# A change to a kernel

A Trainium2 kernel in raw Bass. Each change is traced through the code before it is run; then its result is given, and at the end why.

## The inputs

From the reference program:

~~~python
kernel_name = 'mk_cond_seq_d1_seqx_r2_45b632'
~~~

The reference program's inputs, by name, type and shape:

~~~text
x: float32 [2, 2048, 512]
cond_1024: float32 [2, 512]
L0_cond_Wqkv: float32 [512, 1536]
L0_cond_Wproj: float32 [512, 512]
L0_cond_bproj: float32 [512]
L0_cond_W1: float32 [512, 2048]
L0_cond_b1: float32 [2048]
L0_cond_W2: float32 [2048, 512]
L0_cond_b2: float32 [512]
L0_cond_g1: float32 [512]
L0_cond_be1: float32 [512]
L0_cond_g2: float32 [512]
L0_cond_be2: float32 [512]
L0_cond_Wada: float32 [512, 3072]
L0_cond_bada: float32 [3072]
~~~

## The kernel

This version passes the check below. Parts that the changes do not touch are left out, as marked.

~~~python
from collections import namedtuple
from contextlib import ExitStack
import concourse.bass as bass
from concourse import mybir
F32 = mybir.dt.float32
F32R = mybir.dt.float32r
BF16 = mybir.dt.bfloat16
ACT = mybir.ActivationFunctionType
ALU = mybir.AluOpType
AX = mybir.AxisListType
P = 128
BATCH, SEQ, D = 2, 2048, 512
HEADS, HD = 16, 32
HID = 4 * D
TOK = BATCH * SEQ
KT = D // P
HT = HID // P
CH = 512
NCH = TOK // CH
TT = CH // P
GH = P // HD
NG = BATCH * HEADS // GH
KEYT = SEQ // P
QC = SEQ // CH
SCALE = float(HD) ** -0.5
EPS = 1e-5
NEG = -1e30
LOWEST = -3e38
V_BADA, V_G1, V_BE1, V_G2, V_BE2, V_B1 = 0, 24, 28, 32, 36, 40
V_ROWS = 56
M_SHA, M_SCA, M_GTA, M_SHM, M_SCM, M_GTM = 0, 4, 8, 12, 16, 20
def raw(ap):
    return ap.bitcast(F32)
def terms(a_hi, a_lo, b_hi, b_lo):
    return ((a_hi, b_hi), (a_lo, b_hi), (a_hi, b_lo))
def await_count(eng, carrier, sem, value):
    eng.wait_ge(sem, value)
    eng.sem_inc(carrier, 1)
Stage = namedtuple("Stage", "sync gpsimd scalar vector tensor")
class Common:
    def __init__(self, nc, ctx):
        self.sems = ctx
        def sb(name, shape, dt=F32):
            return ctx.enter_context(nc.sbuf_tensor(name, shape, dt))
        def dram(name, shape):
            return nc.dram_tensor(name, shape, F32, kind="Internal").ap()
        self.ident = sb("ident", [P, P])
        self.mask_row = sb("mask_row", [P, CH], BF16)
        self.ones = sb("ones", [P, P])
        self.vcol = sb("vcol", [P, V_ROWS])
        self.cond_t = sb("cond_t", [P, KT, BATCH])
        self.mod = sb("mod", [P, BATCH, 24])
        self.aff1 = sb("aff1", [P, BATCH, 2, KT])
        self.aff2 = sb("aff2", [P, BATCH, 2, KT])
        self.qk = dram("qk_scratch", (2, 2, D, TOK))
        self.v = dram("v_scratch", (TOK, D))
        self.m = dram("m_scratch", (QC, 2, GH * CH))
        self.o = dram("o_scratch", (NG, P, SEQ))
        self.x2 = dram("x2_scratch", (TOK, D))
        self.xm2 = dram("xm2_scratch", (D, TOK))
        self.gates = dram("gate_scratch", (2 * BATCH * KT, P))
        self.o_stored = [ctx.enter_context(nc.semaphore(f"b_o_stored{u}")) for u in range(2)]
        self.x0_loaded = ctx.enter_context(nc.semaphore("b_x0_loaded"))
        self.x1_loaded = ctx.enter_context(nc.semaphore("b_x1_loaded"))
        self.o_loaded = [ctx.enter_context(nc.semaphore(f"b_o_loaded{n}")) for n in range(3)]
        self.o_hi_ready = ctx.enter_context(nc.semaphore("b_o_hi_ready"))
        self.o_lo_ready = ctx.enter_context(nc.semaphore("b_o_lo_ready"))
        self.xb_ready = ctx.enter_context(nc.semaphore("b_x_with_bias_ready"))
        self.x2_ready = ctx.enter_context(nc.semaphore("b_x2_ready"))
        with ExitStack() as staged:
            self.xn = staged.enter_context(nc.sbuf_tensor("xn", [P, TT, D], F32))
            self.y32 = staged.enter_context(nc.sbuf_tensor("y32", [P, 2, CH], F32))
        self.gate = sb("gate", [P, 2, BATCH, D])
        self.gbias = sb("gbias", [P, BATCH, D])
class Early:
    MROW = GH * TT
    def __init__(self, nc, ctx):
        def sb(name, shape, dt=F32):
            return ctx.enter_context(nc.sbuf_tensor(name, shape, dt))
        def over(*parts):
            with ExitStack() as staged:
                return [staged.enter_context(nc.sbuf_tensor(name, shape, dt)) for name, shape, dt in parts]
        self.w_raw, self.ada, _, self.st_v, self.xs = over(
            ("w_raw", [P, KT, 3 * D], F32), ("ada", [P, KT, 2 * D], F32), ("rest_of_qx", [P, 4 * CH], F32),
# ... lines 85 to 96 stand in the diff
        self.v_sb = sb("v_sb0", [P, KEYT, P])
        self.q_st = sb("q_st", [P, 2, GH, CH], F32R)
        self.part = sb("part", [P, 2, self.MROW, QC])
        self.mcol = sb("mcol", [P, 2, self.MROW])
        self.m_hi = sb("m_hi", [self.MROW, 2, P], F32R)
        self.m_lo = sb("m_lo", [self.MROW, 2, P], F32R)
        self.v_stored = ctx.enter_context(nc.semaphore("a_v_stored"))
class Sums:
    def __init__(self, plan, pooled):
        self.plan, self.pooled = plan, pooled
        self.adds, self.released, done = [], [], 0
        for s, (pos, kt) in enumerate(plan.steps):
            chosen = pooled[plan.order[pos]]
            if kt not in chosen:
                self.released.append(done)
            elif kt == chosen[0]:
                self.released.append(done + 1)
            else:
                done += 1
                self.adds.append(s)
                self.released.append(done)
        self.NA = done
    def direct(self, s):
        pos, kt = self.plan.steps[s]
        return kt not in self.pooled[self.plan.order[pos]]
    def first_direct(self, s):
        pos, _ = self.plan.steps[s]
        return self.direct(s) and not any(self.direct(r) for r in range(s) if self.plan.steps[r][0] == pos)
    def first_add(self, s):
        pos, kt = self.plan.steps[s]
        return kt == self.pooled[self.plan.order[pos]][1]
    def added(self, pos):
        return self.pooled[self.plan.order[pos]] != ()
class Plan:
    POOLED = {3: (0, 1, 2, 3, 4, 5, 6, 8, 9, 10, 12, 13), 2: (0, 1, 2, 3, 4, 5, 6, 8, 9), 1: (0, 1, 2, 4, 5), 0: ()}
    POOLED_LAST = {3: (0, 1, 2, 4, 5, 6, 8, 9, 10, 12), 2: (0, 1, 4, 7), 1: (), 0: ()}
    def __init__(self):
        self.order = list(range(QC))[::-1]
        self.steps = [(pos, kt) for pos, c in enumerate(self.order) for kt in range((c + 1) * TT)]
        self.NS = len(self.steps)
        self.NB = self.NS // 2
        self.last = [self.steps.index((pos, (c + 1) * TT - 1)) for pos, c in enumerate(self.order)]
        self.last_block = [s // 2 for s in self.last]
        LATER, LAST, HELD, PROJECT = 3, 14, 8, 17
        self.batch = [[(pos, h, t, kc, min(CH, (c * TT + t + 1) * P - kc * CH))
                       for h in range(GH) for t in range(TT) for kc in range(c + 1)[::-1]]
                      for pos, c in enumerate(self.order)]
        longest, shortest, LEAD, SHARE = self.batch[0], self.batch[QC - 1], 8, 5
        mixed = shortest[:LEAD]
        for n, it in enumerate(shortest[LEAD:]):
            mixed += longest[SHARE * n:SHARE * (n + 1)] + [it]
        end = len(mixed)
        mixed += longest[end - len(shortest):]
        mixed.insert(end + LATER, QC - 1)
        work = []
        for pos, found in ((1, self.batch[1]), (2, self.batch[2]), (QC - 1, mixed)):
            work += [*found[:LATER], pos - 1, *found[LATER:]]
        self.sums = {True: Sums(self, self.POOLED), False: Sums(self, self.POOLED_LAST)}
        self.NA = self.sums[True].NA
        self.selects = [s for s in range(self.NS) if self.diagonal(s)]
# ... lines 157 to 159 left out
        weight = {b: self.load(b) for b in range(1, self.NB + 1)}
        span, total, spent, at, passed = sum(weight.values()), sum(price), 0, 0, 0
        self.items, self.items_at = [], {b: [] for b in weight}
        for t in range(FROM, FROM + self.NB):
            b = t if t >= 1 else t + self.NB
            passed += weight[b]
            while at < len(work) and ((spent + price[at] / 2) * span <= passed * total or t == FROM + self.NB - 1):
                self.items_at[b].append((t < 1, len(self.items)))
                self.items.append(work[at])
                spent += price[at]
                at += 1
# ... lines 171 to 180 left out
        self.tail, self.tail_at = self.items[:self.early + len(first)], {b: [] for b in range(1, self.NB + 2)}
# ... lines 182 to 184 left out
        at = 0
        for b in range(2, self.NB + 2):
            until = len(rest) * min(b - 1, LAST - 1) // (LAST - 1)
            found = rest[at:until]
            at = until
# ... lines 190 to 193 left out
            if b > self.NB:
# ... lines 195 to 211 left out
    def normed(self, b):
        return next((pos for pos in range(QC) if (self.last_block[pos] + 1) % self.NB + 1 == b), None)
# ... lines 214 to 235 left out
    def through(self, pos, more=True):
        return self.queue(more).index(self.batch[pos][-1]) + 1
# ... lines 238 to 246 left out
def phase_qkv(nc, K, E, L, x, cond, wada, bada, vecs, wqkv):
    with ExitStack() as ctx:
# ... lines 249 to 254 left out
        NT = 3 * D // P
# ... lines 256 to 258 left out
        w_hi = sb("w_hi", [P, KT, 3 * D], F32R)
        w_lo = sb("w_lo", [P, KT, 3 * D], F32R)
# ... lines 261 to 317 left out
        mx_ready = sem("a_mx_ready")
# ... lines 319 to 323 left out
        E.c_ready, E.acc_ready, E.acc_free, E.mx_ready, E.mx_free = c_ready, acc_ready, acc_free, mx_ready, mx_free
        held = sem("a_wait_carrier")
        held_dve = sem("a_dve_wait_carrier")
        def part(w):
            return slice(w * D, (w + 1) * D)
# ... lines 329 to 337 left out
        def summed(n, j):
            start = sum(c for at, c in sums.items() if at < (n, j))
# ... lines 340 to 344 left out
        def opened(n, j):
            start = sum(c for at, c in count.items() if at < (n, j))
# ... lines 347 to 353 left out
        def sync(sp):
            def load_ada(n):
                cols = slice(n * D, (n + 1) * D)
# ... lines 357 to 365 left out
            for at, v in vecs:
                n = v.shape[0] // P
                sp.dma_start(vrow[at:at + n, :], v.rearrange("(t p) -> t p", p=P)).then_inc(v_loaded, 16)
# ... lines 369 to 382 left out
            for n in range(2, NCH):
# ... lines 384 to 388 left out
                if n == 2:
# ... lines 390 to 392 left out
                    for m in range(KT):
                        cols = slice(M0 * P + m * D, M0 * P + (m + 1) * D)
# ... lines 395 to 479 left out
        def vector(dve):
# ... lines 481 to 507 left out
            def norm(n, u):
                at = [2]
                def link_next(ins):
                    at[0] += 1
                    lk(n, at[0], ins)
# ... lines 513 to 588 left out
            def item(i):
# ... lines 590 to 594 left out
                if kc == L.order[pos]:
                    await_count(dve, held_dve, mx_ready, i + 1)
                    nc.vector.tensor_tensor_reduce(unused[:, bank(i), 0:w], src[:, 0:w], K.mask_row[:, CH - w:], 1.0, LOWEST,
                                                   ALU.add, ALU.max, most).then_inc(mx_free, 1)
                else:
                    dve.wait_ge(mx_ready, i + 1)
# ... lines 601 to 604 left out
            def turned(i, m):
                dve.wait_ge(mx_ready, i + 1)
# ... lines 607 to 644 left out
        def tensor(pe):
# ... lines 646 to 682 left out
            def body(n, u, more):
# ... lines 684 to 686 left out
                for j in range(0 if n else KT, NT):
                    if more and 0 <= j - ahead(n) < KT:
                        turn(n + 1, j - ahead(n))
                    pe.wait_ge(acc_free, NT * n + j + 1)
                    if j % KT == 0:
                        pe.wait_ge(w_split[j // KT], KT if j >= KT else 1)
                    for t in range(KT):
                        if j < 2 * KT:
                            cols = slice(j * P, (j + 1) * P)
                            ops = terms(w_hi[:, t, cols], w_lo[:, t, cols], xm_hi[:, u, t, :], xm_lo[:, u, t, :])
                        else:
                            cols = slice((j - 2 * KT) * P, (j - 2 * KT + 1) * P)
                            ops = terms(xm_hi[:, u, t, cols], xm_lo[:, u, t, cols], w_hi[:, t, 2 * D:], w_lo[:, t, 2 * D:])
                        for k, (a, b) in enumerate(ops):
                            ins = nc.tensor.matmul(acc[j % 4][:, :], a, b, start=(t == 0 and k == 0),
                                                   stop=(t == KT - 1 and k == 2))
                        if t == KT - 1:
                            ins.then_inc(acc_ready, 1)
                        for i in opened(n, j)[t:t + 1]:
                            item(i)
                        for at in modulated(n, j)[t:t + 1]:
                            modulation(*at)
                    if (n, j) == (QC, 3):
                        pe.wait_ge(small_dve, 3)
                        nc.tensor.transpose(misc[0:2 * BATCH * KT, 0:P], gcol[:, :, :, :].rearrange("p w b t -> p (w b t)"),
                                            K.ident[:, :]).then_inc(small_pe, 1)
            def modulation(m, part_of, b):
                if m == part_of == b == 0:
                    pe.wait_ge(mod_summed, KT * KT * BATCH)
                at = 2 * ((m * KT + part_of) * BATCH + b)
                ins = nc.tensor.matmul(misc[:, at:at + 2], mod_acc[:, m, b, part_of * P:(part_of + 1) * P], K.ones[:, 0:2],
                                       start=True, stop=True)
                if at == 2 * ((M1 - M0) * BATCH - 1):
                    ins.then_inc(small_pe, 1)
            def item(i):
                it, out = L.opening[i], mx[bank(i)]
                if last_user(i) >= 0:
                    pe.wait_ge(mx_free, last_user(i) + 1)
                if i == 0:
                    pe.wait_ge(small_dve, 4)
                if i == WIDE:
                    pe.wait_ge(tp_free, KT * NCH + 2)
                if isinstance(it, int):
                    pe.wait_ge(mcol_ready, 1)
                    nc.tensor.transpose(out[0:E.MROW, 0:P], E.mcol[:, 0, :], K.ident[:, :]).then_inc(mx_ready, 1)
                    return
                pos, h, t, kc, w = it
                if i in (0, len(L.batch[0])):
                    pe.wait_ge(qx_loaded[pos], 48)
                if pos == 0 and h == t == 0:
                    pe.wait_ge(k_loaded[kc], 48)
                nc.tensor.matmul(out[:, 0:w], E.qx_st[0:3 * HD, pos, h, t * P:(t + 1) * P],
                                 E.k_st[0:3 * HD, h, kc * CH:kc * CH + w], start=True, stop=True).then_inc(mx_ready, 1)
            for t in range(2):
                turn(0, t)
            all_chunks(body)
            for i in opened(NCH, 0):
                item(i)
        return Stage(sync, gpsimd, scalar, vector, tensor)
def phase_attention(nc, K, E, L, x, wproj, bproj):
    ROWS, MROWS = 3 * HD, 3 * HD + 2
# ... lines 748 to 754 stand in the diff
        def pb(name, shape):
            return ctx.enter_context(nc.psum_tensor(name, shape, F32))
        def sem(name):
            return K.sems.enter_context(nc.semaphore(name))
        k_st = [E.k_st, sb("k_st1", [P, GH, SEQ], F32R)]
        qx_st, q_st = E.qx_st, E.q_st
        v_sb = [E.v_sb, sb("v_sb1", [P, KEYT, P])]
        prob = sb("prob", [P, BUF, GH, CH])
        psum_k = sb("psum_k", [P, 2, GH, CH])
        o_raw = sb("o_raw", [P, 2, CH])
        o_sb = sb("o_sb", [P, 2, CH])
        r_turn = sb("r_turn", [P, CH // SQ, SQ])
        r_inv = sb("r_inv", [P, CH // SQ, 1])
        unused = sb("unused", [P, 2 * RING, CH], BF16)
        part, mcol, m_hi, m_lo = E.part, E.mcol, E.m_hi, E.m_lo
        st = [pb(f"st{i}", [P, CH]) for i in range(RING)]
        mx = [pb(f"mx{i}", [P, CH]) for i in range(RING)]
        o_ps = pb("o_ps", [P, CH])
        r_ps = pb("r_ps", [P, CH])
        ones_ready = sem("b_ones_ready")
        k_loaded = [[sem(f"b_k_loaded{u}{kc}") for kc in range(QC)] for u in range(2)]
        v_loaded = [sem(f"b_v_loaded{u}") for u in range(2)]
        q_loaded = [sem(f"b_q_loaded{u}") for u in range(2)]
        qx_loaded = [sem(f"b_qx_loaded{u}") for u in range(2)]
        m_ready = sem("b_m_ready")
        m_stored = sem("b_m_stored")
        mx_ready = sem("b_mx_ready")
        mx_free = sem("b_mx_free")
        mcol_ready = sem("b_mcol_ready")
        st_ready = sem("b_st_ready")
        exp_done = sem("b_exp_done")
        masked = sem("b_masked")
        pv_done = sem("b_pv_done")
        pool_added = sem("b_pool_added")
        r_ready = sem("b_r_ready")
        r_taken = sem("b_r_taken")
        r_inverted = sem("b_r_inverted")
        r_spread = sem("b_r_spread")
        o_copied = sem("b_o_copied")
        o_done = sem("b_o_done")
        o_stored = K.o_stored
        o_sb_free = sem("b_o_sb_free")
        p_loaded = sem("b_p_loaded")
        p_ready = sem("b_p_ready")
        p_hi_ready = sem("b_p_hi_ready")
        p_split = sem("b_p_split")
        gates_loaded = sem("b_gates_loaded")
        gbias_ready = sem("b_gbias_ready")
        o_loaded, o_hi_ready, o_lo_ready = K.o_loaded, K.o_hi_ready, K.o_lo_ready
        E.item_taken, E.o_copied, E.r_taken = mx_free, o_copied, r_taken
        held = sem("b_wait_carrier")
        held_dve = sem("b_dve_wait_carrier")
        held_pool = sem("b_pool_wait_carrier")
        def st_count(g, tiles):
            return GH * L.NS * g + tiles + 1
        def exp_count(g, tiles):
            return GH * L.NS * g + tiles + 1
        def pv_count(g, steps):
            return L.NS * g + steps + BUF
        def add_count(g, n):
# ... lines 815 to 821 left out
        def ready_count(g, n, more=True):
            return L.NR * g + L.readied[more][n]
        def before(i):
            return max(0, i - RING + 1)
        def per_group(eng, body):
            for g in range(NG):
                body(g, g % 2, g > 0, g < NG - 1)
        def sync(sp):
# ... lines 830 to 837 left out
                                 .rearrange("(h r) n -> r h n", r=HD)).then_inc(k_loaded[u][kc], 16)
            def load_queries(g, pos, dst, loaded):
                b, gg = place(g)
                for row, hl in enumerate((0, 0, 1)):
                    sp.dma_start(raw(dst[row * HD:(row + 1) * HD, pos % 2, :, :]),
                                 K.qk[0, hl, bass.ds(gg * P, P), bass.ds(b * SEQ + L.order[pos] * CH, CH)]
                                 .rearrange("(h r) n -> r h n", r=HD)).then_inc(loaded[pos % 2], 16)
            def load_qx(g, pos):
                load_queries(g, pos, qx_st, qx_loaded)
            def load_v(g, u):
                b, gg = place(g)
                sp.dma_start(v_sb[u][:, :, :],
                             K.v[bass.ds(b * SEQ, SEQ), bass.ds(gg * P, P)].rearrange("(t p) d -> p t d", p=P)).then_inc(v_loaded[u], 16)
            def load_m(pos):
                sp.dma_start(raw(q_st[ROWS:MROWS, pos % 2, :, :]),
                             K.m[pos, :, :].rearrange("a (h n) -> a h n", h=GH)).then_inc(q_loaded[pos % 2], 16)
            def store_m_load_q(g, pos):
                load_queries(g, pos, q_st, q_loaded)
                await_count(sp, held, m_ready, 2 * (QC * g + pos + 1))
                for hl, t in enumerate((m_hi, m_lo)):
                    sp.dma_start(K.m[pos, hl, :].rearrange("(r n) -> r n", n=P), raw(t[:, pos % 2, :])).then_inc(m_stored, 16)
                await_count(sp, held, m_stored, 32 * (QC * g + pos + 1) + 64)
                load_m(pos)
            def jobs_done(g, pos, more):
                await_count(sp, held, mx_ready, ready_count(g, L.through(pos, more), more))
            def steps_done(g, pos):
                await_count(sp, held, st_ready, st_count(g, GH * (L.last[pos] + 1)))
            def store_o(g, pos):
                await_count(sp, held, o_done, QC * g + pos + 1 + 2)
                c = L.order[pos]
                sp.dma_start(K.o[bass.ds(g, 1), :, c * CH:(c + 1) * CH].rearrange("g r n -> (g r) n"),
                             o_sb[:, pos % 2, :]).then_inc(o_stored[pos % 2], 16)
            def stored_o(g, pos):
                await_count(sp, held, o_stored[pos % 2], 16 * (2 * g + pos // 2 + 1))
                sp.sem_inc(o_sb_free, 1)
            sp.sem_inc(q_loaded[0], 64)
            sp.sem_inc(v_loaded[0], 16)
            for u in range(2):
                sp.sem_inc(qx_loaded[u], 48)
            for kc in range(QC):
                sp.sem_inc(k_loaded[0][kc], 48)
            sp.sem_inc(m_stored, 64 + 32)
            load_qx(0, 2)
            sp.wait_ge(E.v_ready, NCH)
            sp.dma_start(K.v[(NCH - 1) * CH:NCH * CH, :].rearrange("(t p) d -> p t d", p=P), E.last_v).then_inc(E.v_stored, 16)
            sp.wait_ge(E.v_stored, 16 * (NCH + 1))
            for half in range(2):
                sp.wait_ge(E.qk_stored[half], 32 * (NCH + 1))
            def body(g, u, after, more):
                if after:
                    last_o(g - 1)
                await_count(sp, held, st_ready, st_count(g, 0))
                if more:
                    for kc in range(QC)[::-1]:
                        load_k(g + 1, 1 - u, kc)
                await_count(sp, held, pv_done, pv_count(g, 0))
                if more:
                    load_v(g + 1, 1 - u)
                else:
                    load_projection()
# ... lines 898 to 915 stand in the diff
                steps_done(g, 1)
                store_m_load_q(g, 3)
                store_o(g, 1)
                stored_o(g, 1)
                if more:
                    jobs_done(g, 0, more)
                    load_qx(g + 1, 2)
                    steps_done(g, 2)
                    store_m_load_q(g + 1, 0)
                else:
                    steps_done(g, 2)
                    load_o(1)
                store_o(g, 2)
                stored_o(g, 2)
                if not more:
                    steps_done(g, QC - 1)
                    load_o(2)
                    load_x(1, K.x1_loaded)
                    store_o(g, QC - 1)
            def load_o(n):
                sp.dma_start(E.o_in[n][:, :, :], K.o[0:KT, :, n * CH:(n + 1) * CH].rearrange("g p n -> p g n")).then_inc(o_loaded[n], 16)
            def load_x(n, loaded):
                sp.dma_start(E.xs_c[n][:, :, :], x[n * CH:(n + 1) * CH, :].rearrange("(t p) d -> p t d", p=P)).then_inc(loaded, 16)
            def load_projection():
                sp.dma_start(E.p_raw[:, :, :], wproj.rearrange("(t p) n -> p t n", p=P)).then_inc(p_loaded, 16)
                sp.dma_start(K.gate[:, :, :, :].rearrange("p w b d -> p (w b d)"),
                             K.gates.rearrange("(a r) n -> a (r n)", a=1).broadcast_to([P, 2 * BATCH * D])).then_inc(gates_loaded, 16)
                for b in range(BATCH):
                    sp.dma_start(K.gbias[:, b, :], bproj.rearrange("(a n) -> a n", a=1).broadcast_to([P, D])).then_inc(gates_loaded, 16)
            def last_o(g):
                store_o(g, QC - 1)
                stored_o(g, QC - 1)
            per_group(nc.sync, body)
        def gpsimd(pool):
            pool.sem_inc(pool_added, L.NA)
            pool.wait_ge(E.acc_ready, 3 * KT * NCH + 1)
            nc.gpsimd.memset(raw(k_st[1][ROWS:MROWS, :, :]), 1.0).then_inc(ones_ready, 1)
            pool.wait_ge(ones_ready, 1)
            def select(g, s):
                n, m = L.selects.index(s), L.mid(s)
                await_count(pool, held_pool, exp_done, exp_count(g, GH * (s + 1)))
                tri = prob[:, s % BUF, :, m:m + P]
                nc.gpsimd.affine_select(out=tri, in_=tri, compare_op=ALU.is_ge, fill=0.0, base=0,
                                        pattern=[[0, GH], [1, P]], channel_multiplier=-1).then_inc(masked, 1)
            def add(g, s, more):
                n = L.sums[more].adds.index(s)
                pos, kt = L.steps[s]
                m = L.mid(s)
                dst = psum_k[:, pos % 2, :, m:]
                pool.wait_ge(exp_done, exp_count(g, GH * (s + 1)))
                if L.diagonal(s):
                    pool.wait_ge(masked, mask_count(g, L.selects.index(s) + 1))
                if L.sums[more].first_add(s):
                    pool.wait_ge(r_ready, r_count(g, 1 if pos == 2 else -1))
                    src = prob[:, (s - 1) % BUF, :, m:]
                else:
                    pool.wait_ge(pool_added, add_count(g, n))
                    src = dst
                nc.gpsimd.tensor_tensor(dst, src, prob[:, s % BUF, :, m:], ALU.add).then_inc(pool_added, 1)
            def body(g, u, after, more):
                for s in range(L.NS):
                    if s in L.selects:
                        select(g, s)
                    if s - 1 in L.sums[more].adds:
                        add(g, s - 1, more)
                    if not more and 0 <= s - FIRST_LOW < KT:
                        o_low(0, s - FIRST_LOW)
                if not more:
                    for t in range(KT):
                        o_low(1, t)
            def o_low(n, t):
                pool.wait_ge(o_hi_ready, KT * n + t + 1)
                nc.gpsimd.tensor_tensor(E.o_lo[n][:, t, :], E.o_in[n][:, t, :], raw(E.o_hi[n][:, t, :]), ALU.subtract).then_inc(o_lo_ready, 1)
            per_group(nc.gpsimd, body)
        def scalar(act):
            act.sem_inc(exp_done, 1)
            act.sem_inc(o_done, 2)
            act.sem_inc(o_copied, 1)
            def exps(g, s, more):
                m = L.mid(s)
                act.wait_ge(pv_done, pv_count(g, s + 1 - BUF))
                n = L.sums[more].released[s - BUF] if s >= BUF else L.sums[True].released[s - BUF] - L.NA
                act.wait_ge(pool_added, add_count(g, n))
                for h in range(GH):
                    n = GH * s + h
                    act.wait_ge(st_ready, st_count(g, n + 1))
                    nc.scalar.activation(prob[:, s % BUF, h, m:], st[n % RING][:, m:], ACT.Exp, scale=SCALE).then_inc(exp_done, 1)
            def weights_high(b):
                act.wait_ge(p_ready, b + 1)
                for half in range(2):
                    tiles = slice(2 * half, 2 * half + 2)
                    nc.scalar.activation(E.p_hi[b][:, tiles, :], E.p_full[b][:, tiles, :], ACT.Copy).then_inc(p_hi_ready, 1)
# ... lines 1008 to 1014 stand in the diff
                act.wait_ge(pv_done, pv_count(g, L.last[pos] + 1))
                act.wait_ge(o_done, QC * g + pos + 1)
                nc.scalar.activation(o_raw[:, pos % 2, :], o_ps[:, :], ACT.Copy).then_inc(o_copied, 1)
            def body(g, u, after, more):
                for b in range(1, L.NB + 1):
                    for s in (2 * b, 2 * b + 1):
                        if s < L.NS:
# ... lines 1022 to 1031 stand in the diff
            exps(0, 1, True)
            per_group(nc.scalar, body)
        def vector(dve):
            dve.sem_inc(mx_free, L.begun + 2)
            dve.sem_inc(mcol_ready, 1)
            dve.sem_inc(m_ready, 2)
            dve.sem_inc(r_taken, 1)
            def item(g, pre, ready, it, bank, spare):
                if isinstance(it, int):
                    return turn(g, ready, it, bank)
                if L.project(it):
                    return residual(ready, it[1], bank)
                pos, h, t, kc, w = it
                most = part[:, pos % 2, h * TT + t, kc:kc + 1]
                if it is L.batch[pos][0] and QC * g + pos >= 2:
                    dve.wait_ge(mcol_ready, QC * g + pos - 1)
                if kc == L.order[pos]:
                    await_count(dve, held_dve, mx_ready, ready + 1)
                    nc.vector.tensor_tensor_reduce(spare[:, 0:w], bank[:, 0:w], K.mask_row[:, CH - w:], 1.0, LOWEST,
                                                   ALU.add, ALU.max, most).then_inc(mx_free, 1)
                else:
                    dve.wait_ge(mx_ready, ready + 1)
                    nc.vector.tensor_reduce(most, bank[:, 0:w], AX.X, ALU.max).then_inc(mx_free, 1)
                if it is L.batch[pos][-1]:
                    dve.wait_ge(mx_free, pre + 1 + 2)
                    nc.vector.tensor_reduce(mcol[:, pos % 2, :], part[:, pos % 2, :, 0:L.order[pos] + 1],
                                            AX.X, ALU.max).then_inc(mcol_ready, 1)
            def with_bias():
                dve.wait_ge(K.x0_loaded, 16)
                dve.wait_ge(gbias_ready, 1)
                for s in range(TT):
                    nc.vector.tensor_tensor(E.xs_c[0][:, s, :], K.gbias[:, 0, :], E.xs_c[0][:, s, :], ALU.add).then_inc(K.xb_ready, 1)
            def residual(ready, s, bank):
                dve.wait_ge(mx_ready, ready + 1)
                dve.wait_ge(K.xb_ready, s + 1)
                nc.vector.tensor_tensor(E.xs_c[0][:, s, :], bank[:, :], E.xs_c[0][:, s, :], ALU.add).then_inc(K.x2_ready, 1)
                dve.wait_ge(K.x2_ready, s + 1)
                dve.sem_inc(mx_free, 1)
            def turn(g, ready, pos, bank):
                n = QC * g + pos
                dve.wait_ge(mx_ready, ready + 1)
                dve.wait_ge(m_stored, 32 * n + 32)
                m = bank[0:E.MROW, 0:P]
                nc.vector.tensor_scalar(m_hi[:, pos % 2, :], m, -1.0, None, ALU.mult).then_inc(m_ready, 1)
                dve.wait_ge(m_ready, 2 * n + 1)
                nc.vector.scalar_tensor_tensor(out=m_lo[:, pos % 2, :], in0=m, scalar=-1.0, in1=raw(m_hi[:, pos % 2, :]),
                                               op0=ALU.mult, op1=ALU.subtract).then_inc(m_ready, 1)
                dve.wait_ge(m_ready, 2 * n + 2)
                dve.sem_inc(mx_free, 1)
            def turn_sums(g, pos):
                dve.wait_ge(r_ready, r_count(g, pos + 1))
                nc.vector.transpose(r_turn[:, :, :].rearrange("p b i -> p (b i)"), r_ps[:, :]).then_inc(r_taken, 1)
            def normalise(g, pos, bank):
                n = QC * g + pos
                dve.wait_ge(r_taken, n + 2)
                nc.vector.reciprocal(r_inv[:, :, :], r_turn[:, :, 0:1]).then_inc(r_inverted, 1)
                dve.wait_ge(r_inverted, n + 1)
                nc.vector.transpose(bank[:, :].rearrange("p (b i) -> p b i", i=SQ),
                                    r_inv[:, :, :].broadcast_to([P, CH // SQ, SQ])).then_inc(r_spread, 1)
                dve.wait_ge(r_spread, n + 1)
                dve.wait_ge(o_copied, n + 2)
                dve.wait_ge(o_sb_free, n + 1)
                nc.vector.tensor_tensor(o_sb[:, pos % 2, :], o_raw[:, pos % 2, :], bank[:, :], ALU.mult).then_inc(o_done, 1)
                dve.wait_ge(o_done, n + 1 + 2)
            def slot(g, d, i, pos_group, more):
                it, pre, bank = L.queue(more)[i], item_count(g + d, i), mx[i % RING]
                if not L.norm(it):
                    return item(L.group(g + d, it), pre, ready_count(g + d, i, more), it, bank, unused[:, i % RING, :])
                dve.wait_ge(mx_free, pre + 2)
                if pos_group is not None:
                    normalise(pos_group, it[1], bank)
                dve.sem_inc(mx_free, 1)
            def body(g, u, after, more):
                for b in range(1, L.NB + 1):
                    if not more and L.projected(b) and L.projected(b)[0] == 0:
                        with_bias()
                    for d, i in L.stream(b, more):
                        slot(g, d, i, g if b > 1 else g - 1 if after else None, more)
                    if b - 1 in L.last_block:
# ... lines 1111 to 1120 stand in the diff
            def gate_weights(b):
                dve.wait_ge(gates_loaded, 16 * (1 + BATCH))
                dve.wait_ge(p_loaded, 16)
                for t in range(KT):
                    ins = nc.vector.tensor_tensor(E.p_full[b][:, t, :], E.p_raw[:, t, :], K.gate[:, 0, b, :], ALU.mult)
                ins.then_inc(p_ready, 1)
            def gate_bias():
                nc.vector.tensor_tensor(K.gbias[:, :, :], K.gbias[:, :, :], K.gate[:, 0, :, :], ALU.mult).then_inc(gbias_ready, 1)
            def weights_low(b):
                dve.wait_ge(p_hi_ready, 2 * b + 2)
                nc.vector.tensor_tensor(E.p_lo[b][:, :, :], E.p_full[b][:, :, :], raw(E.p_hi[b][:, :, :]), ALU.subtract).then_inc(p_split, 1)
            dve.sem_inc(o_sb_free, 2)
            for i in range(L.begun, L.early):
                slot(-1, 1, i, None, True)
            per_group(nc.vector, body)
        def tensor(pe):
            pe.sem_inc(st_ready, 1)
            pe.sem_inc(pv_done, BUF)
            def item(g, u, it, out, free):
                pe.wait_ge(mx_free, free)
                if isinstance(it, int):
                    pe.wait_ge(mcol_ready, QC * g + it + 1)
                    nc.tensor.transpose(out[0:E.MROW, 0:P], mcol[:, it % 2, :], K.ident[:, :]).then_inc(mx_ready, 1)
                    return
                pos, h, t, kc, w = it
                if it is L.batch[pos][0]:
                    pe.wait_ge(qx_loaded[pos % 2], 48 * (2 * g + pos // 2 + 1))
                if pos == 0 and h == t == 0:
                    pe.wait_ge(k_loaded[u][kc], 48 * (g // 2 + 1))
                nc.tensor.matmul(out[:, 0:w], qx_st[0:ROWS, pos % 2, h, t * P:(t + 1) * P],
                                 k_st[u][0:ROWS, h, kc * CH:kc * CH + w], start=True, stop=True).then_inc(mx_ready, 1)
            def stream_items(g, u, b, more, at):
                found = L.stream(b, more)
                for rank, (d, i) in enumerate(found):
                    it = L.queue(more)[i]
                    if L.slot(rank, len(found)) in at and not L.norm(it) and not L.project(it):
                        turned = (d + L.group(0, it)) % 2
                        item(L.group(g + d, it), 1 - u if turned else u, it, mx[i % RING], item_count(g + d, i))
            def scores(g, u, s, between=lambda h: None):
                pos, kt = L.steps[s]
                m = L.mid(s)
                if kt == 0:
                    pe.wait_ge(q_loaded[pos % 2], 64 * (2 * g + pos // 2 + 1))
                for h in range(GH):
                    n = GH * s + h
                    pe.wait_ge(exp_done, exp_count(g, before(n)))
                    nc.tensor.matmul(st[n % RING][:, m:], k_st[u][0:MROWS, h, kt * P:(kt + 1) * P],
                                     q_st[0:MROWS, pos % 2, h, m:], start=True, stop=True).then_inc(st_ready, 1)
                    between(h)
            def product(g, u, s, more):
                pos, kt = L.steps[s]
                m = L.mid(s)
                end = s == L.last[pos]
                if s == 0:
                    pe.wait_ge(v_loaded[u], 16 * (g // 2 + 1))
                if kt == 0:
                    pe.wait_ge(o_copied, QC * g + pos + 1)
                pe.wait_ge(exp_done, exp_count(g, GH * (s + 1)))
                if L.diagonal(s):
                    pe.wait_ge(masked, mask_count(g, L.selects.index(s) + 1))
# ... lines 1181 to 1205 left out
            def project(g, s, i, t):
# ... lines 1207 to 1214 left out
                for k, (a, c) in enumerate(terms(E.o_hi[0][:, t, cols], E.o_lo[0][:, t, cols], E.p_hi[0][:, t, :], E.p_lo[0][:, t, :])):
                    ins = nc.tensor.matmul(out[:, :], a, c, start=(t == 0 and k == 0), stop=(t == KT - 1 and k == 2))
                if t == KT - 1:
                    ins.then_inc(mx_ready, 1)
            def body(g, u, after, more):
                for b in range(1, L.NB + 1):
                    share = None if more else L.projected(b)
                    if share and b == L.NB:
# ... lines 1223 to 1246 left out
            pe.sem_inc(mx_ready, L.readied[True][L.begun])
# ... lines 1248 to 1255 left out
def phase_project_mlp(nc, K, E, L, x, w1, w2, b2, out):
    with ExitStack() as ctx:
        def sb(name, shape, dt=F32):
            return ctx.enter_context(nc.sbuf_tensor(name, shape, dt))
        def over(*parts):
            with ExitStack() as staged:
                return [staged.enter_context(nc.sbuf_tensor(name, shape, dt)) for name, shape, dt in parts]
# ... lines 1263 to 1272 left out
        o_hi, o_lo, o_in, xs = E.o_hi, E.o_lo, E.o_in, E.xs_c
        _, xn, y = over(("kept", [P, 12, KT, D], F32), ("p_xn", [P, TT, D], F32), ("p_y", [P, 2, KT, CH], F32))
        g_hi, g_lo, w1_hi3, w1_lo3, xr, w2_hi3, w1_hi2, *at = over(
# ... lines 1276 to 1280 left out
        w1_hi, w1_lo = [first[0], at[1], w1_hi2, w1_hi3], [first[1], at[0], at[4], w1_lo3]
        w2_hi, w2_lo = [first[2], at[3], at[5], w2_hi3], [first[3], at[2], at[6], at[7]]
        gbias = sb("m_gbias", [P, BATCH, D])
        xm_hi = sb("m_xm_hi", TILE, F32R)
        xm_lo = sb("m_xm_lo", TILE, F32R)
        ms = sb("m_xs", [P, TT, D])
        g32 = sb("m_g32", [P, 2, CH])
        gated = sb("m_gated", [P, 2, D])
# ... lines 1289 to 1295 left out
        acc = [pb(f"p_acc{i}", [P, D]) for i in range(TT)]
# ... lines 1297 to 1339 left out
        def sync(sp):
            def load_o(n):
                b = batch(n)
                if b:
                    for u in range(2):
                        sp.wait_ge(K.o_stored[u], 16 * 2 * NG)
                cols = slice((n % (NCH // BATCH)) * CH, (n % (NCH // BATCH) + 1) * CH)
                sp.dma_start(o_in[n % OB][:, :, :], K.o[b * KT:(b + 1) * KT, :, cols].rearrange("g p n -> p g n")).then_inc(o_loaded[n % OB], 16)
# ... lines 1348 to 1363 left out
            for b in range(BATCH):
                sp.dma_start(gbias[:, b, :], b2.rearrange("(a n) -> a n", a=1).broadcast_to([P, D])).then_inc(b_loaded, 16)
            sp.wait_ge(x2_ready, TT)
            load_o(OB)
            store_x2(0)
            for n in range(NCH):
# ... lines 1370 to 1375 left out
                if n + OB + 1 < NCH:
                    sp.wait_ge(acc_ready, TT * (n + 1))
                    load_o(n + OB + 1)
# ... lines 1379 to 1405 left out
        def gpsimd(pool):
            def low(n):
                if n >= OB:
                    pool.wait_ge(xn_ready, TT * (n - OB + 1))
                for t in range(KT):
                    pool.wait_ge(hi_ready, KT * (n - 2) + t + 1)
                    nc.gpsimd.tensor_tensor(o_lo[n % OB][:, t, :], o_in[n % OB][:, t, :], raw(o_hi[n % OB][:, t, :]),
# ... lines 1413 to 1424 left out
        def scalar(act):
            def high(n):
                act.wait_ge(o_loaded[n % OB], 16 * (n // OB + 1))
                for t in range(KT):
                    nc.scalar.activation(o_hi[n % OB][:, t, :], o_in[n % OB][:, t, :], ACT.Copy).then_inc(hi_ready, 1)
# ... lines 1430 to 1581 left out
        def tensor(pe):
            def project(n, s):
                if n > 1:
                    pe.wait_ge(x2_ready, TT * (n - 1) + s + 1)
                elif s:
                    pe.wait_ge(E.item_taken, L.NI * (NG - 1) + LATEST + s)
                cols = slice(s * P, (s + 1) * P)
                b = batch(n)
                for t in range(KT):
# ... lines 1591 to 1595 left out
                    for k, (a, c) in enumerate(terms(o_hi[n % OB][:, t, cols], o_lo[n % OB][:, t, cols], E.p_hi[b][:, t, :], E.p_lo[b][:, t, :])):
# ... lines 1597 to 1643 left out
            pe.wait_ge(E.o_copied, QC * NG + 1)
            pe.wait_ge(E.r_taken, QC * NG + 1)
# ... lines 1646 to 1727 left out
~~~

## The check

Each version is built for the chip and then run in the instruction-level simulator with its race detector on. The run must end, and the outputs must be finite and agree with the reference within bounds. A version can fail by a data race, a semaphore race, a deadlock, NaN or inf, wrong values, a read of memory that it has not written, or a refusal by the build. The simulator fills memory that was never written with NaN and refuses most reads of bytes that still belong to an earlier tile.

## Change 1, to the kernel above

~~~diff
--- before.py
+++ after.py
@@ -85,12 +85,12 @@
             ("st_v", [P, TT, D], F32), ("xs", [P, 2, TT, D], F32))
         self.mod_raw, self.mod_acc = over(("mod_raw", [P, KT, KT, D], F32), ("mod_acc", [P, KT, BATCH, D], F32))
         at = over(*((f"{n}{b}", [P, KT, D], F32R) for b in range(BATCH) for n in ("p_hi", "p_lo")),
-                  *((n, [P, KT, CH], F32R) for n in ("o_hi0", "under_x0", "o_lo0", "o_lo1", "o_hi1", "o_lo2", "o_hi2")))
+                  *((n, [P, KT, CH], F32R) for n in ("o_lo0", "o_hi0", "under_x0", "o_lo1", "o_hi1", "o_lo2", "o_hi2")))
         self.p_hi, self.p_lo = at[0:4:2], at[1:4:2]
-        self.o_hi, self.o_lo = [at[4], at[8], at[10]], [at[6], at[7], at[9]]
-        at = over(*((n, [P, KT, D], F32) for n in ("under_p_hi0", "p_full0", "under_p_hi1", "p_full1", "under_o_hi0", "x0", "o_in0",
+        self.o_hi, self.o_lo = [at[5], at[8], at[10]], [at[4], at[7], at[9]]
+        at = over(*((n, [P, KT, D], F32) for n in ("under_p_hi0", "p_full0", "under_p_hi1", "p_full1", "o_in0", "under_o_hi0", "x0",
                                                    "o_in1", "under_o_hi1", "o_in2", "under_o_hi2", "x1")))
-        self.p_full, self.o_in, self.xs_c = at[1:4:2], [at[6], at[7], at[9]], [at[5], at[11]]
+        self.p_full, self.o_in, self.xs_c = at[1:4:2], [at[4], at[7], at[9]], [at[6], at[11]]
         _, self.p_raw = over(("under_p_raw", [P, 6, KT, D], F32), ("p_raw", [P, KT, D], F32))
         self.k_st = sb("k_st0", [P, GH, SEQ], F32R)
         self.qx_st = sb("qx_st", [P, 2, GH, CH], F32R)
@@ -748,7 +748,7 @@
     BUF = 5
     RING = 3
     SQ = 32
-    PREPARE, FIRST_HIGH, FIRST_LOW = 7, 13, 28
+    PREPARE, FIRST_HIGH, FIRST_LOW = 13, 15, 30
     with ExitStack() as ctx:
         def sb(name, shape, dt=F32):
             return ctx.enter_context(nc.sbuf_tensor(name, shape, dt))
@@ -898,18 +898,18 @@
                 jobs_done(g, 1, more)
                 load_qx(g, 3)
                 store_m_load_q(g, 1)
-                if not more:
-                    sp.wait_ge(p_ready, BATCH)
-                    load_o(0)
                 jobs_done(g, 2, more)
                 if more:
                     load_qx(g + 1, 0)
+                else:
+                    load_o(0)
                 steps_done(g, 0)
                 store_m_load_q(g, 2)
                 jobs_done(g, 3, more)
                 if more:
                     load_qx(g + 1, 1)
                 else:
+                    sp.wait_ge(p_ready, BATCH)
                     load_x(0, K.x0_loaded)
                 store_o(g, 0)
                 stored_o(g, 0)
@@ -1008,7 +1008,7 @@
             def o_high(n):
                 act.wait_ge(o_loaded[n], 16)
                 if n == 0:
-                    act.wait_ge(mx_ready, ready_count(NG - 1, L.through(2, False), False))
+                    act.wait_ge(mx_ready, ready_count(NG - 1, L.through(QC - 1, False), False))
                 for t in range(KT):
                     nc.scalar.activation(E.o_hi[n][:, t, :], E.o_in[n][:, t, :], ACT.Copy).then_inc(o_hi_ready, 1)
             def copy(g, pos):
@@ -1022,10 +1022,10 @@
                             exps(g, s, more)
                         elif more:
                             exps(g + 1, s - L.NS, more)
-                    if not more and 0 <= b - 1 - PREPARE < BATCH:
-                        weights_high(b - 1 - PREPARE)
+                    if not more and b in (PREPARE + 1, PREPARE + 3):
+                        weights_high(b // (PREPARE + 3))
                     if not more and b in (FIRST_HIGH, L.NB):
-                        o_high(0 if b == FIRST_HIGH else 1)
+                        o_high(b // L.NB)
                     if b - 1 in L.last_block:
                         copy(g, L.last_block.index(b - 1))
             exps(0, 0, True)
@@ -1111,10 +1111,10 @@
                         turn_sums(g, L.last_block.index(b - 1))
                     if not more and 0 <= b - PREPARE < BATCH:
                         gate_weights(b - PREPARE)
-                    if not more and b - PREPARE == 2 * BATCH:
+                    if not more and b == PREPARE + 3:
                         gate_bias()
-                    if not more and 0 <= b - 2 - PREPARE < BATCH:
-                        weights_low(b - 2 - PREPARE)
+                    if not more and b in (PREPARE + 2, PREPARE + 4):
+                        weights_low(b // (PREPARE + 4))
                 if not more:
                     for d, i in L.stream(L.NB + 1, more):
                         slot(g, d, i, g, more)
~~~

### Trace

1. Hunks in order.
- Early overlays: `o_lo0`, `o_hi0`, `under_x0` and `o_in0`, `under_o_hi0`, `x0` are permuted within one 24 KiB stretch; the indices into `at` change.
- Constants: `PREPARE` 7 to 13, `FIRST_HIGH` 13 to 15, `FIRST_LOW` 28 to 30.
- Sync: `load_o(0)` moves after `jobs_done(g, 2)`; the `p_ready` wait moves before `load_x(0)`.
- `o_high(0)` waits for the items through batch 3 instead of batch 2.
- Scalar: `weights_high` at b = 14 and 16; `o_high` index by `b // L.NB`.
- Vector: `gate_bias` at b = 16, `weights_low` at b = 15 and 17; `gate_weights` at 13 and 14 through `PREPARE`.

2. Addresses, in KiB from the base of the overlays. Real tiles: `k_st0` 4*2048*4 = 32, so 0-32; `qx_st` 16, so 32-48, with half 0 at 32-40 and half 1 at 40-48; `v_sb0` 48-56; `q_st` 56-72. The first overlay has four 8 KiB weight tiles at 0-32, then `o_lo0` 32-40, `o_hi0` 40-48, `under_x0` 48-56, `o_lo1` 56-64. The indices are at[4] = `o_lo0`, at[5] = `o_hi0`, at[7] = `o_lo1`, at[8] = `o_hi1`, matching the new lists. The second overlay has `o_in0` at[4] 32-40, `under_o_hi0` 40-48, `x0` at[6] 48-56, `o_in1` at[7]. `p_raw` skips 6*8 = 48, so it is at 48-56. Totals are unchanged. `o_lo0` still lies exactly on `o_in0`, and no name points at an `under_` tile.

3. Does `load_o(0)` overwrite live queries? It writes 32-40, that is `qx_st` half 0, used by pos 0 and 2. The last group's pos 0 items precede its batch 1 in the work order, and batch 2 follows. `jobs_done(g, 2, more)` waits on `mx_ready` through the last item of batch 2, and matmuls complete in program order. With `more` false the load of group g+1 pos 0 is skipped. Pos 3 uses half 1. The half is free.

4. The wait `sp.wait_ge(p_ready, BATCH)` left `load_o(0)`. It protected `p_raw` at 48-56 from the old `o_in0`. `o_in0` no longer touches `p_raw`; `x0` does, and the wait now stands before `load_x(0, ...)`. `p_ready` reaches 2 after the last multiply of `gate_weights(1)`, the last read of `p_raw`. `x0` also covers `v_sb0`: the last group is g = 7, u = 1, and uses `v_sb[1]`; group 6's products were awaited by `pv_count(g, 0)` before `load_projection`. That access is ordered.

5. `o_hi0` now covers half 1, read by pos 3 items. ACT waits `ready_count(NG - 1, L.through(QC - 1, False), False)`, so every batch 3 matmul is complete before the write. The new wait fits the new address.

6. Can this stronger wait stall for ever? NS = 16+12+8+4 = 40, NB = 20. ACT waits in block 15 after exps 30 and 31. The rest of the last queue is dealt by `len(rest) * min(b - 1, LAST - 1) // (LAST - 1)` with LAST = 14, so at b = 14 all is dealt. PE reaches these items in block 14, before scores 32 that would need a later exp. They need `mx_free` from DVE's block 14 stream, which precedes DVE's wait in `weights_low(0)` at 15. Even a norm slot in block 15 needs from ACT only `o_copied`, from its copy at b = 14 (last_block is 7, 13, 17, 19). Lines 190 to 211 are left out, so the treatment of held items is not seen, but what is printed gives no cycle.

7. Weight pipeline between ACT and DVE. DVE b = 13: `gate_weights(0)`, `p_ready` 1. ACT b = 14: 14 // 16 = 0, waits 1, raises `p_hi_ready` to 2. DVE b = 14: `p_ready` 2. DVE b = 15: 15 // 17 = 0, waits 2. ACT b = 16: 16 // 16 = 1, waits 2, raises to 4. DVE b = 17: 17 // 17 = 1, waits 4. Each wait points to an earlier block of the other engine. `turn_sums` for pos 1 in DVE b = 14 waits for PE sums of steps up to 27, which ACT finished in block 13. `p_lo0` over `p_full0` is written by an in-place subtract after both ACT halves. `p_hi` and `p_full` lie over `k_st0`, idle in group 7.

8. `o_high`: 15 // 20 = 0, 20 // 20 = 1. Correct indices. Its `o_loaded[0]` comes from a load issued after batch 2, which needs nothing from ACT block 15.

9. Pool. At s = 30 `o_low(0, 0)` waits for `o_hi_ready` 1, raised after exps 30 and 31. Could exp 31 need Pool past s = 30? It waits `pv_done` for products through step 26 and adds released for step 26. POOLED_LAST for c = 2 is (0, 1, 4, 7), steps 16, 17, 20, 23; there are none after. The diagonals of pos 1 are steps 24-27, selected already; those of pos 2 are 32-35, later. So Pool blocks there, ACT proceeds, and Pool resumes. `o_low(0, 3)` comes at s = 33, needing at most exps of block 16. PE projects from `PROJECT` = 17. No cycle. The subtract reads `o_in[0]` and writes the same bytes once `o_hi_ready` shows that ACT has read the slice.

10. `gate_bias` at b = 16 and `with_bias` at the first block with `projected(b)[0] == 0`. Both are on DVE, so a start at 16 or lower would hang on `gbias_ready`. PROJECT = 17 is printed, and `with_bias` runs at the beginning of block 17, one block after. `projected` itself is left out. The gates were awaited by `gate_weights` at 13.

11. Sync's new wait before `load_x(0)` delays `store_o(g, 0)` and `store_m_load_q(g, 3)`. Does DVE block 14 need either? `o_sb_free` starts at 2, and normalise n = 29 needs 30, given by stores through n = 27. Pos 2 normalises in block 19. The q load for pos 3 is needed at step 36, block 18. Thus `p_ready` 2 arrives without them, and the SP queue continues. `with_bias` in block 17 needs `x0_loaded`; SP issues it once DVE b = 14 is over.

12. The last phase takes `E.o_hi, E.o_lo, E.o_in, E.xs_c` by name. The tiles were only permuted among three slots with the same mutual overlaps. The late weight tiles of lines 1263 to 1280 may overlay 32-56; those lines are left out and fixed by address, so this stays open. `kept` covers 96 KiB, which still includes all of them.

13. Weighing: every printed new overlap has its wait moved with it. The riskiest access is the ACT write of `o_hi0` over `qx_st` half 1, closed by `L.through(QC - 1, False)`; next is `x0` over `p_raw`, closed by the moved `p_ready` wait. What remains is the unseen overlay of the last phase and the unseen schedule. The forecast is a pass.

Verdict before the run: it passes the check (chance of passing: 81 in 100).

### Result

The version passed the check. It also gave the right result on a Trainium2 chip.

## Why change 1 passed

A near version deadlocked:

~~~text
DeadlockException: Deadlock detected!
simulate(): machine quiescent with 8 timeline(s) still parked — deadlock:
  Core 0: PE waits for PL, PL waits for ACT, ACT waits for PE.
  Core 0: PE is stuck at I-21442 (EventSemaphore, just before kernel.py:1216): b_o_lo_ready (Sem108) is 3 and must be >= 4. PL I-2095 (TensorTensor, kernel.py:988) would add 1, but comes 2 instructions after I-2092, where PL is stuck; 4 more instructions would add to it.
  Core 0: PL is stuck at I-2092 (EventSemaphore, just before kernel.py:958): b_exp_done (Sem184) is 1258 and must be >= 1261. ACT I-5704 (Activation, kernel.py:1002) would add 1, but ACT is stuck at it; 22 more instructions would add to it.
[cut]
~~~

From that version to this one:

~~~diff
--- before.py
+++ after.py
@@ -749,5 +749,5 @@
     RING = 3
     SQ = 32
-    PREPARE, FIRST_HIGH, FIRST_LOW = 13, 15, 31
+    PREPARE, FIRST_HIGH, FIRST_LOW = 13, 15, 30
     with ExitStack() as ctx:
         def sb(name, shape, dt=F32):
~~~

The tightest place is where Pool's `o_low(0, t)` sits among its `select` calls. The constant `FIRST_LOW = 30` puts t = 3 at s = 33.

In the last group, g = 7, `select` at s waits for 4 * 40 * 7 + 4(s + 1) + 1. For s = 33 that is 1257, the end of ACT's block 16. `PROJECT` is 17, and the lines that use it are left out; the message fits it, since in the near version PE stopped only after the scores of step 33. Pool can therefore give the fourth `o_lo_ready` before PE needs it.

The near version differs only in `FIRST_LOW = 31`. There t = 3 comes at s = 34, a diagonal step, behind a `select` that waits for 1261. The message shows this number, with `b_exp_done` at 1258: 137 tiles are done, so step 34 has only its first. PE waits for `b_o_lo_ready` 4 at 3, before it issues more scores. ACT likely waits on `st_ready` for the second tile of step 34. Pool waits for ACT, which closes the cycle the message prints.

The rule comes from the code and the message: an in-order engine must not put a signal behind a wait that needs work which the signal's consumer issues only after its own wait for that signal. The moved buffers are guarded by `jobs_done(g, 2, more)` before `load_o(0)`, by `L.through(QC - 1, False)` and by `sp.wait_ge(p_ready, BATCH)` before `load_x(0, K.x0_loaded)`. Weaker waits there: not run.

The trace in hindsight. The forecast was right. Step 9 decided it: it placed `o_low(0, 3)` "at s = 33, needing at most exps of block 16" and set that against `PROJECT` 17. One step later is the near version's deadlock. Step 13 ranked the `o_hi0` write as riskiest and did not note this margin of one.

Recounted: `last_block` 7, 13, 17, 19; `o_sb_free` 2 + 28 = 30 for n = 29; `kept` 96 KiB.

Steps 6, 10 and 12 rested partly on left-out lines: PE's order within a block, `projected`, and the late weight overlays. Steps 9 and 11 likewise take PE's order of scores and projections for granted, though those lines are left out. The pass settles these doubts in the simulator, and the correct chip result agrees for the run made.

To carry over. When a change shifts the step at which an in-order engine does side work, compute for the last piece the count its preceding wait needs, and check that this count is reached before the consumer of that piece blocks.
